# A change to a kernel

A Trainium2 kernel in raw Bass. Each change is traced through the code before it is run; then its result is given, and at the end why.

## The inputs

From the reference program:

~~~python
kernel_name = 'mk_early_fusion_d2_tok_img768_r4_703fcb'
~~~

The reference program's inputs, by name, type and shape:

~~~text
x: float32 [16, 3, 96, 96]
txt: float32 [16, 32, 192]
L0_tok_W: float32 [192, 768]
L0_attn_norm_scale: float32 [192]
L0_attn_norm_bias: float32 [192]
L0_attn_W_attn: float32 [192, 576]
L0_attn_b_attn: float32 [576]
L0_attn_W_proj: float32 [192, 192]
L0_attn_b_proj: float32 [192]
L0_attn_sinks: float32 [12]
L0_attn_rezero: float32 [1]
L0_ffn_Wr: float32 [16, 192]
L0_ffn_W1: float32 [16, 192, 768]
L0_ffn_b1: float32 [16, 768]
L0_ffn_W2: float32 [16, 768, 192]
L0_ffn_b2: float32 [16, 192]
L1_attn_qkv_weight: float32 [576, 192]
L1_attn_qkv_bias: float32 [576]
L1_attn_proj_weight: float32 [192, 192]
L1_attn_proj_bias: float32 [192]
L1_ffn_enc_w: float32 [192, 64]
L1_ffn_enc_b: float32 [64]
L1_ffn_sw_w: float32 [64, 8]
L1_ffn_sw_b: float32 [8]
L1_ffn_w1: float32 [8, 192, 64]
L1_ffn_b1: float32 [8, 64]
L1_ffn_w2: float32 [8, 64, 192]
L1_ffn_b2: float32 [8, 192]
~~~

## The kernel

This version passes the check below. Parts that the changes do not touch are left out, as marked.

~~~python
from contextlib import ExitStack
import concourse.bass as bass
from concourse import mybir
ALU = mybir.AluOpType
ACT = mybir.ActivationFunctionType
F32 = mybir.dt.float32
BF16 = mybir.dt.bfloat16
AX_X = mybir.AxisListType.X
P = 128
B = 16
NPATCH = 36
NTXT = 32
T = NPATCH + NTXT
C = 192
C1 = C - P
HEADS = 12
HD = C // HEADS
SLOT = 32
NG = HEADS // 4
HALF = 6 * T
PF = 6
E0, F0 = 16, 768
E1, R1 = 8, 64
FC = F0 // P
TOK = B * T
TOPK = 2
S = P
NBLK = (TOPK * TOK + E0 * (S - 1)) // S
NPICK = TOPK * B
MAXB = -(-TOK // S)
ROUND = 12582912.0
U32 = mybir.dt.uint32
I32 = mybir.dt.int32
RC = E1 * R1 // P
G4 = 4 * T
EPS = 1e-5
MASKED = -1.0e30
def fusion_kernel(nc, t, out):
    with ExitStack() as ctx:
        def sb(name, shape, dt=F32):
            return ctx.enter_context(nc.sbuf_tensor(name, shape, dt))
        def sem(name):
            return ctx.enter_context(nc.semaphore(name))
        bank = [ctx.enter_context(nc.psum_tensor(f"bank{i}", [P, 512], F32)) for i in range(8)]
# ... lines 45 to 52 left out
        w_tok = sb("w_tok", [P, PF, C])
        qkv_w0 = [sb(f"qkv_w0_{l}", [P, 3 * C]) for l in range(2)]
        qkv_w1 = [sb(f"qkv_w1_{l}", [C1 + 1, 3 * C]) for l in range(2)]
        proj_w = [sb(f"proj_w{l}", [P, NG, C]) for l in range(2)]
        proj_b = [sb(f"proj_b{l}", [T, C]) for l in range(2)]
# ... lines 58 to 73 left out
        xn = sb("xn", [T, C])
        xT0, xT1 = sb("xT0", [P, T]), sb("xT1", [C1 + 1, T])
        v_all = sb("v_all", [T, B, HEADS, HD])
        v_cur = sb("v_cur", [T, HEADS, SLOT])
# ... lines 78 to 141 left out
        (ln_kept, pick_done, count_ps, sort_step, who_ready, rb_set, who_ps, rows_ready, idx_set, xg_ps, xs_sb, hid_ps, hid_sb, who_part,
         blk_ps, ys_done, moe_done) = (sem(x) for x in (
             "ln_kept", "pick_done", "count_ps", "sort_step", "who_ready", "rb_set", "who_ps", "rows_ready", "idx_set", "xg_ps",
             "xs_sb", "hid_ps", "hid_sb", "who_part", "blk_ps", "ys_done", "moe_done"))
        (filled, patch_ps, patch_sb, stats_done, sqrt_done, ln_step, ln_done, xn_done, xT_ps, xT_sb, v_ps, qk_ps, v_sb,
         rope_mul, qk_done, qkT_ps, q_sb, k_sb, s_ps, top_raw, top_done, s_sub, e_done, sink_done, pT_ps, pT_sb, o_ps,
         den_done, rden_done, p_done, v_set, b_added, oT_sb, y_ps, h_done) = (sem(x) for x in (
             "filled", "patch_ps", "patch_sb", "stats_done", "sqrt_done", "ln_step", "ln_done", "xn_done", "xT_ps",
             "xT_sb", "v_ps", "qk_ps", "v_sb", "rope_mul", "qk_done", "qkT_ps", "q_sb", "k_sb", "s_ps", "top_raw",
             "top_done", "s_sub", "e_done", "sink_done", "pT_ps", "pT_sb", "o_ps", "den_done", "rden_done", "p_done",
             "v_set", "b_added", "oT_sb", "y_ps", "h_done"))
# ... lines 153 to 157 left out
        ln_rows = nc.dram_tensor("ln_rows", (TOK, C), F32, kind="Internal").ap()
        y_rows = nc.dram_tensor("y_rows", (TOPK * TOK + NBLK * S, C), F32, kind="Internal").ap()
        consts = [
            (w_tok[:, :, :], t["wtokT"]), (patches[:, :, :, :], t["patchT"]), (ident[:, :], t["ident"]),
            (h[NPATCH:T, :, :], t["txt"].rearrange("b n c -> n b c")),
            (qkv_w0[0][:, :], t["qkv0"][0:P]), (qkv_w1[0][0:C1, :], t["qkv0"][P:C]), (qkv_w1[0][C1:C1 + 1, :], t["bqkv0"]),
            (ln_scale0[:, :], t["nscale"][0:P]), (ln_scale1[:, :], t["nscale"][P:C]),
            (ln_bias0[:, :], t["nbias"][0:P]), (ln_bias1[:, :], t["nbias"][P:C]),
# ... lines 166 to 171 left out
            (tok1[:, :], t["tok1"]), (pad[:, :], t["pad"]),
            (qkv_w0[1][:, :], t["qkv1"][0:P]), (qkv_w1[1][0:C1, :], t["qkv1"][P:C]), (qkv_w1[1][C1:C1 + 1, :], t["bqkv1"]),
            (proj_w[1][:, :, :], t["proj1"]), (proj_b[1][:, :], t["bproj1"].to_broadcast([T, C])),
            (enc_w0[:, :], t["encw"][0:P]), (enc_w1[0:C1, :], t["encw"][P:C]), (enc_w1[C1:C1 + 1, :], t["encb"]),
# ... lines 176 to 179 left out
        FILLS = 9
        ALL_IN = 16 * len(consts)
        def blk(m, k):
            return 2 * m + k, k % 2, m + k // 2 + 1
        def positive(x):
            return not isinstance(x, int) or x > 0
        DEPTH = 5
        def in_flight(s, lag):
            return not isinstance(s, int) or lag <= s < B + lag
        block = ctx.enter_context(nc.Block())
        @block.sync
        def _(sp):
# ... lines 192 to 195 left out
            def expert_of(j):
                e = sp.value_load(expert_i[0:1, bass.ds(j, 1)], min_val=0, max_val=E0 - 1)
                return bass.ds(e, 1)
            def load_first(m, k):
                j, p, u = blk(m, k)
                e = expert_of(j)
                if positive(j - 1):
                    sp.wait_ge(hid_ps, 2 * (j - 1))
                w1 = t["w1"][e, :, :].rearrange("o k f -> (o k) f")
                sp.dma_start(w1a[p][:, :], w1[0:P]).then_inc(w1_in[p], 16)
                sp.dma_start(w1b[p][0:C1, :], w1[P:C]).then_inc(w1_in[p], 16)
                sp.dma_start(w1b[p][C1:C1 + 1, :], t["b1"][e, :]).then_inc(w1_in[p], 16)
            def load_second(m, k):
                j, p, u = blk(m, k)
                e = expert_of(j)
                if positive(j - 1):
                    sp.wait_ge(blk_ps, j - 1)
                    sp.wait_ge(ys_done, j - 1)
                w2 = t["w2"][e, :, :].rearrange("o (c p) n -> (o p) c n", p=P)
                sp.dma_start(w2a[p][:, :, :], w2).then_inc(w2_in[p], 16)
                sp.dma_start(b2a[p][:, :], t["b2"][e, :].to_broadcast([P, C])).then_inc(w2_in[p], 16)
# ... lines 217 to 222 left out
            load_first(0, 3)
            load_second(0, 2)
            with sp.Fori(1, NBLK // 2 - 1) as m:
                for k in range(2):
                    load_first(m, k + 2)
                    load_second(m, k + 1)
            load_second(NBLK // 2 - 1, 1)
            for p in range(2):
                sp.wait_ge(y_out[p], 16 * (NBLK // 2))
            for k in range(TOPK):
                sp.dma_start(yk[k][:, :, :], y_rows[k * TOK:(k + 1) * TOK].rearrange("(b t) c -> t b c", b=B)) \
                    .then_inc(picks_in, 16)
            sp.wait_ge(yout_done, B)
            sp.dma_start(out.rearrange("b n c -> n b c"), yout[:, :, :]).then_inc(out_sent, 16)
            sp.wait_ge(out_sent, 16)
        @block.gpsimd
        def _(pool):
            nc.gpsimd.memset(qk[:, :, :], 0.0).then_inc(filled, 1)
            nc.gpsimd.memset(kT[:, :, :, :], 0.0).then_inc(filled, 1)
            nc.gpsimd.memset(v_cur[:, :, :], 0.0).then_inc(filled, 1)
            nc.gpsimd.memset(xT1[:, :], 1.0).then_inc(filled, 1)
            nc.gpsimd.memset(XT1[:, :], 1.0).then_inc(filled, 1)
            nc.gpsimd.memset(encT[:, :], 1.0).then_inc(filled, 1)
            for p in range(2):
                nc.gpsimd.memset(xs1[p][:, :], 1.0).then_inc(filled, 1)
            nc.gpsimd.memset(ones16[:, :], 1.0).then_inc(filled, 1)
            pool.wait_ge(filled, FILLS)
            pool.wait_ge(const_in, ALL_IN)
            def attention(l):
                base = l * B
                def set_v(b):
                    pool.wait_ge(v_sb, base + b + 1)
                    if positive(base + b):
                        pool.wait_ge(o_ps, base + b)
                    nc.gpsimd.tensor_copy(v_cur[:, :, 0:HD], v_all[:, b, :, :]).then_inc(v_set, 1)
                def add_bias(b):
                    pool.wait_ge(xn_done, 2 * base + b + 1)
                    nc.gpsimd.tensor_tensor(h[:, b, :], h[:, b, :], proj_b[l][:, :], ALU.add).then_inc(b_added, 1)
                def rope_add(b):
                    pool.wait_ge(rope_mul, b + 1)
                    if positive(b):
                        pool.wait_ge(qkT_ps, b)
                    nc.gpsimd.tensor_tensor(qk[:, :, 0:HD], rope_a[:, :, :], rope_b[:, :, :],
                                            ALU.add).then_inc(qk_done, 1)
                def divide(b):
                    pool.wait_ge(rden_done, base + b + 1)
                    if positive(base + b):
                        pool.wait_ge(pT_ps, base + b)
                    nc.gpsimd.tensor_tensor(prob[:, :, :], sc[:, :, :],
                                            rden[:, :].unsqueeze(2).to_broadcast([T, HEADS, T]),
                                            ALU.mult).then_inc(p_done, 1)
                def step(s):
                    if l == 0 and in_flight(s, 1):
                        rope_add(s - 1)
                    if in_flight(s, 3):
                        set_v(s - 3)
                    if in_flight(s, 0):
                        add_bias(s)
                    if in_flight(s, 2):
                        divide(s - 2)
                for s in range(DEPTH + 1):
                    step(s)
                with pool.Fori(DEPTH + 1, B - 1, 2) as s:
                    step(s)
                    step(s + 1)
                for s in range(B, B + DEPTH):
                    step(s)
            pool.wait_ge(rb_set, 1)
            attention(0)
            def add_ln(b):
                pool.wait_ge(xn_done, B + b + 1)
                nc.gpsimd.tensor_tensor(h[:, b, :], h[:, b, :], xn[:, :], ALU.add).then_inc(f_hadd, 1)
                nc.gpsimd.tensor_copy(xn_all[:, b, :], xn[:, :]).then_inc(ln_kept, 1)
            with pool.Fori(0, B) as b:
                add_ln(b)
            def take_waits():
                nc.gpsimd.tensor_tensor(tick[:, :], tok1[0:1, 0:1], tok1[0:1, 0:1], ALU.add)
            def fetch(m, k, n):
                j, p, u = blk(m, k)
                if positive(u - 1):
                    pool.wait_ge(x_in[p], 16 * (u - 1))
                    pool.wait_ge(xg_ps, j - 1)
                pool.wait_ge(rows_ready, 1)
                nc.gpsimd.tensor_copy(idx_in[p][:, :], row_in[:, bass.ds(j, 1)]).then_inc(idx_set, 1)
                pool.wait_ge(idx_set, n)
                pool.wait_ge(ln_stored, 16)
                take_waits()
                nc.gpsimd.indirect_dma_start(xg[p][:, :], None, ln_rows,
                                             bass.IndirectOffsetOnAxis(idx_in[p][:, 0:1], 0)).then_inc(x_in[p], 16)
            def store(m, k, n):
                j, p, u = blk(m, k)
                if positive(u - 1):
                    pool.wait_ge(y_out[p], 16 * (u - 1))
                pool.wait_ge(rows_ready, 1)
                nc.gpsimd.tensor_copy(idx_out[p][:, :], row_out[:, bass.ds(j, 1)]).then_inc(idx_set, 1)
                pool.wait_ge(idx_set, n)
                pool.wait_ge(ys_done, j + 1)
                take_waits()
                nc.gpsimd.indirect_dma_start(y_rows, bass.IndirectOffsetOnAxis(idx_out[p][:, 0:1], 0), ys[p][:, :],
                                             None).then_inc(y_out[p], 16)
            for k in range(4):
                fetch(0, k, k + 1)
            for k in range(2):
                store(0, k, 2 * k + 5)
                fetch(1, k + 2, 2 * k + 6)
            with pool.Fori(1, NBLK // 2 - 2) as m:
                for k in range(2):
                    store(m, k, 4 * m + 2 * k + 5)
                    fetch(m, k + 4, 4 * m + 2 * k + 6)
            for k in range(4):
                store(NBLK // 2 - 2, k, 2 * NBLK - 3 + k)
            attention(1)
            def chunk_marks(g):
                pool.wait_ge(oneT_sb, 4)
                pool.wait_ge(f_y_ps, 4 * g) if positive(g) else None
                nc.gpsimd.tensor_copy(oneTc16[:, :], oneT[:, bass.ds(g * G4, G4)]).then_inc(oneTc_sb, 1)
                nc.gpsimd.tensor_copy(oneTc[:, :], oneT[:, bass.ds(g * G4, G4)]).then_inc(oneTc_sb, 1)
            chunk_marks(0)
            with pool.Fori(1, B // 4) as g:
                chunk_marks(g)
        @block.scalar
        def _(act):
            def sqrt_var(k):
                act.wait_ge(ln_step, 10 * k + 5)
                nc.scalar.activation(lnv[:, 5, :], lnv[:, 4, :], ACT.Sqrt).then_inc(sqrt_done, 1)
            def attention(l):
                base = l * B
                def evac_qk(b):
                    act.wait_ge(qkT_ps, base + b + 1)
                    act.wait_ge(s_ps, 2 * (base + b))
                    nc.scalar.copy(qT[:, :, :], bank[3][:, 0:NG * T]).then_inc(q_sb, 1)
                    for j in range(4):
                        nc.scalar.copy(kT[SLOT * j:SLOT * j + SLOT, :, j, :],
                                       bank[3][SLOT * j:SLOT * j + SLOT, NG * T:2 * NG * T]).then_inc(k_sb, 1)
                def evac_x(b):
                    act.wait_ge(xT_ps, base + (B if l else 0) + b + 1)
                    act.wait_ge(qk_ps, base + b)
                    if l == 0:
                        nc.scalar.activation(xT0[:, :], bank[0][:, 0:T], ACT.Identity, bias=ln_bias0[:, :],
                                             scale=ln_scale0[:, :]).then_inc(xT_sb, 1)
                        nc.scalar.activation(xT1[0:C1, :], bank[0][0:C1, T:2 * T], ACT.Identity, bias=ln_bias1[:, :],
                                             scale=ln_scale1[:, :]).then_inc(xT_sb, 1)
                    else:
                        nc.scalar.copy(xT0[:, :], bank[0][:, 0:T]).then_inc(xT_sb, 1)
                        nc.scalar.copy(xT1[0:C1, :], bank[0][0:C1, T:2 * T]).then_inc(xT_sb, 1)
                def evac_p(b):
                    act.wait_ge(pT_ps, base + b + 1)
                    if positive(base + b):
                        act.wait_ge(o_ps, base + b)
                    nc.scalar.copy(pT[:, 0:6, :], bank[6][0:T, 0:HALF]).then_inc(pT_sb, 1)
                    nc.scalar.copy(pT[:, 6:12, :], bank[7][0:T, 0:HALF]).then_inc(pT_sb, 1)
                def evac_o(b):
                    act.wait_ge(o_ps, base + b + 1)
                    if positive(base + b):
                        act.wait_ge(y_ps, base + b)
                    nc.scalar.copy(oT[:, :, :], bank[2][:, C:C + NG * T]).then_inc(oT_sb, 1)
                def exp(b):
                    act.wait_ge(s_sub, base + b + 1)
                    nc.scalar.activation(sc[:, :, :], sc[:, :, :], ACT.Exp, scale=0.25).then_inc(e_done, 1)
                    if l == 0:
                        nc.scalar.activation(sink_e[:, b, :], sink_e[:, b, :], ACT.Exp,
                                             scale=0.25).then_inc(sink_done, 1)
                def evac_v(b):
                    act.wait_ge(v_ps, base + b + 1)
                    nc.scalar.copy(v_all[:, b, :, 0:HD],
                                   bank[2][0:T, 0:C].rearrange("p (h d) -> p h d", d=HD)).then_inc(v_sb, 1)
                def step(s):
                    if in_flight(s, 4):
                        evac_o(s - 4)
                    if in_flight(s, 0):
                        evac_x(s)
                    if in_flight(s, 3):
                        evac_p(s - 3)
                    if in_flight(s, 0):
                        evac_v(s)
                    if in_flight(s, 1):
                        evac_qk(s - 1)
                    if in_flight(s, 2):
                        exp(s - 2)
                for s in range(DEPTH + 1):
                    step(s)
                with act.Fori(DEPTH + 1, B - 1, 2) as s:
                    step(s)
                    step(s + 1)
                for s in range(B, B + DEPTH):
                    step(s)
            act.wait_ge(filled, FILLS)
            act.wait_ge(const_in, ALL_IN)
            sqrt_var(0)
            attention(0)
            sqrt_var(1)
            def keep_x0(b):
                act.wait_ge(xT_ps, B + b + 1)
                act.wait_ge(f_log_ps, b)
                nc.scalar.copy(xT0[:, :], bank[0][:, 0:T]).then_inc(f_xT_sb, 1)
                nc.scalar.copy(xT1[0:C1, :], bank[0][0:C1, T:2 * T]).then_inc(f_xT_sb, 1)
            keep_x0(0)
            with act.Fori(1, B) as b:
                keep_x0(b)
            act.wait_ge(f_route, 2)
            nc.scalar.activation(r1[:, :, :], r1[:, :, :], ACT.Exp).then_inc(f_exp, 1)
            def keep_block(m, k):
                j, p, u = blk(m, k)
                act.wait_ge(xg_ps, j + 1)
                if positive(j - 1):
                    act.wait_ge(hid_ps, 2 * (j - 1))
                nc.scalar.copy(xs0[p][:, :], bank[0][:, 0:S]).then_inc(xs_sb, 1)
                nc.scalar.copy(xs1[p][0:C1, :], bank[0][0:C1, S:2 * S]).then_inc(xs_sb, 1)
            def gelu_block(m, k):
                j, p, u = blk(m, k)
                if positive(j - 1):
                    act.wait_ge(blk_ps, j - 1)
                act.wait_ge(hid_ps, 2 * j + 1)
                nc.scalar.activation(hb[p][:, 0:4, :].rearrange("p c s -> p (c s)"), bank[1 + 2 * p][:, 0:4 * S],
                                     ACT.Gelu).then_inc(hid_sb, 1)
                act.wait_ge(hid_ps, 2 * j + 2)
                nc.scalar.activation(hb[p][:, 4:6, :].rearrange("p c s -> p (c s)"), bank[2 + 2 * p][:, 0:2 * S],
                                     ACT.Gelu).then_inc(hid_sb, 1)
            keep_block(0, 0)
            keep_block(0, 1)
            gelu_block(0, 0)
            for k in range(1, 3):
                keep_block(0, k + 1)
                gelu_block(0, k)
            with act.Fori(1, NBLK // 2 - 1) as m:
                for k in range(1, 3):
                    keep_block(m, k + 1)
                    gelu_block(m, k)
            gelu_block(NBLK // 2 - 1, 1)
# ... lines 452 to 454 left out
            def keep_x1(b):
                act.wait_ge(xT_ps, 3 * B + b + 1)
                act.wait_ge(f_enc_ps, b)
                nc.scalar.copy(XT0[:, bass.ds(b * T, T)], bank[0][:, 0:T]).then_inc(f_xT_sb, 1)
                nc.scalar.copy(XT1[0:C1, bass.ds(b * T, T)], bank[0][0:C1, T:2 * T]).then_inc(f_xT_sb, 1)
                act.wait_ge(f_enc_ps, b + 1)
                act.wait_ge(f_log_ps, B + b)
                nc.scalar.copy(encT[0:R1, :], bank[1][0:R1, 0:T]).then_inc(f_enc_sb, 1)
# ... lines 463 to 470 left out
            def gelus(g):
                act.wait_ge(f_y_ps, 4 * g) if positive(g) else None
                for c in range(RC):
                    act.wait_ge(f_hid_ps, g * RC + c + 1)
                    nc.scalar.activation(hid[:, c, :], bank[c][:, 0:G4], ACT.Gelu).then_inc(f_hid_sb, 1)
# ... lines 476 to 479 left out
        def _(dve):
            def row_stats(b):
                nc.vector.bn_stats(stats[:, b, :], h[:, b, :]).then_inc(stats_done, 1)
# ... lines 483 to 507 left out
            def normalise(b, n, also=None):
                if n is not None:
                    dve.wait_ge(xT_ps, n)
                nc.vector.tensor_scalar(xn[:, :], h[:, b, :], mean[:, bass.ds(b, 1)], rstd[:, bass.ds(b, 1)],
                                        ALU.subtract, ALU.mult).then_inc(xn_done, 1)
            def attention(l):
                base = l * B
                xbase = 2 * l * B
                def row_max(b):
                    for j in range(2):
                        dve.wait_ge(s_ps, 2 * (base + b) + 1 + j)
                        nc.vector.tensor_reduce(top[:, b, 6 * j:6 * j + 6],
                                                bank[4 + j][0:T, 0:HALF].rearrange("p (h k) -> p h k", k=T),
                                                AX_X, ALU.max).then_inc(top_raw, 1)
                    dve.wait_ge(top_raw, 2 * (base + b + 1))
                    if l == 0:
                        nc.vector.tensor_tensor(top[:, b, :], top[:, b, :], sinks4[:, :], ALU.max).then_inc(top_done, 1)
                        dve.wait_ge(top_done, b + 1)
                        nc.vector.tensor_tensor(sink_e[:, b, :], sinks4[:, :], top[:, b, :], ALU.subtract)
                    if positive(base + b):
                        dve.wait_ge(p_done, base + b)
                    for j in range(2):
                        ins = nc.vector.tensor_tensor(
                            sc[:, 6 * j:6 * j + 6, :], bank[4 + j][0:T, 0:HALF].rearrange("p (h k) -> p h k", k=T),
                            top[:, b, 6 * j:6 * j + 6].unsqueeze(2).to_broadcast([T, 6, T]), ALU.subtract)
                    ins.then_inc(s_sub, 1)
                def rope(b):
                    dve.wait_ge(qk_ps, base + b + 1)
                    x = bank[1][0:T, 0:2 * C].rearrange("p (h d) -> p h d", d=HD)
                    if l == 1:
                        dve.wait_ge(qkT_ps, base + b)
                        nc.vector.tensor_copy(qk[:, :, 0:HD], x).then_inc(rope_mul, 1)
                        return
                    if not isinstance(b, int) or b:
                        dve.wait_ge(qk_done, b)
                    nc.vector.tensor_tensor(rope_a[:, :, :], x, rope_c[:, :].unsqueeze(1).to_broadcast([T, 2 * HEADS, HD]),
                                            ALU.mult)
                    xs = bank[1][0:T, 0:2 * C].rearrange("p (h i two) -> p h i two", i=HD // 2, two=2)
                    nc.vector.tensor_tensor(
                        rope_b[:, :, :].rearrange("p h (i two) -> p h i two", two=2), xs[:, :, :, ::-1],
                        rope_s[:, :].rearrange("p (i two) -> p i two", two=2).unsqueeze(1)
                        .to_broadcast([T, 2 * HEADS, HD // 2, 2]), ALU.mult).then_inc(rope_mul, 1)
                def residual(b):
                    dve.wait_ge(y_ps, base + b + 1)
                    dve.wait_ge(b_added, base + b + 1)
                    y = bank[0][0:T, 2 * T:2 * T + C]
                    if l == 0:
                        nc.vector.scalar_tensor_tensor(h[:, b, :], y, rezero[:, 0:1], h[:, b, :], ALU.mult,
                                                       ALU.add).then_inc(h_done, 1)
                    else:
                        nc.vector.tensor_tensor(h[:, b, :], y, h[:, b, :], ALU.add).then_inc(h_done, 1)
                    dve.wait_ge(h_done, base + b + 1)
                    row_stats(b)
                def row_sum(b):
                    dve.wait_ge(e_done, base + b + 1)
                    nc.vector.tensor_reduce(den[:, :], sc[:, :, :], AX_X, ALU.add).then_inc(den_done, 1)
                    if l == 0:
                        dve.wait_ge(den_done, 2 * b + 1)
                        dve.wait_ge(sink_done, b + 1)
                        nc.vector.tensor_tensor(den[:, :], den[:, :], sink_e[:, b, :], ALU.add).then_inc(den_done, 1)
                        dve.wait_ge(den_done, 2 * b + 2)
                    else:
                        dve.wait_ge(den_done, 2 * B + b + 1)
                    nc.vector.reciprocal(rden[:, :], den[:, :]).then_inc(rden_done, 1)
                def step(s):
                    if in_flight(s, 5):
                        residual(s - 5)
                    if in_flight(s, 1):
                        rope(s - 1)
                    if in_flight(s, 2):
                        row_max(s - 2)
                    if in_flight(s, -1) and positive(s + 1):
                        normalise(s + 1, xbase + s + 1)
                    if in_flight(s, 2):
                        row_sum(s - 2)
                normalise(0, xbase)
                for s in range(DEPTH):
                    step(s)
                with dve.Fori(DEPTH, B - 2, 2) as s:
                    step(s)
                    step(s + 1)
                for s in range(B - 1, B + DEPTH):
                    step(s)
            dve.wait_ge(const_in, ALL_IN)
            dve.wait_ge(filled, FILLS)
            nc.vector.tensor_copy(ident16[:, :], ident[0:T, 0:T])
            nc.vector.tensor_copy(mask16[:, :].rearrange("p (h k) -> p h k", k=T),
                                  mask_in[:, :].unsqueeze(1).to_broadcast([T, 6, T]))
            nc.vector.tensor_copy(tri16[:, :], tri_in[:, :])
            nc.vector.tensor_copy(sel16[:, :, :].rearrange("p c n -> p (c n)"), sel_in[:, :])
            nc.vector.tensor_scalar(proj_b[0][:, :], proj_b[0][:, :], rezero[:, 0:1], None, ALU.mult).then_inc(rb_set, 1)
            nc.vector.tensor_scalar(sinks4[:, :], sinks[:, :], 4.0, None, ALU.mult)
            for i in range(B // 2):
                dve.wait_ge(patch_ps, i + 1)
                nc.vector.tensor_copy(h[0:NPATCH, 2 * i, :], bank[i % 2][0:NPATCH, 0:C])
                nc.vector.tensor_copy(h[0:NPATCH, 2 * i + 1, :], bank[i % 2][64:64 + NPATCH, 0:C]).then_inc(patch_sb, 1)
                dve.wait_ge(patch_sb, i + 1)
                row_stats(2 * i)
                row_stats(2 * i + 1)
            ln(0, B)
            attention(0)
            ln(1, 2 * B)
            normalise(0, B)
            with dve.Fori(1, B) as b:
                dve.wait_ge(ln_kept, b)
                dve.wait_ge(f_hadd, b)
                normalise(b, B + b)
            dve.wait_ge(f_log_ps, B)
            bc = lambda x, n: x.unsqueeze(2).to_broadcast([T, B, n])
            logit0 = bank[2][0:T, 0:B * E0].rearrange("p (b e) -> p b e", e=E0)
            nexp = iota[0:T, 0:E0].unsqueeze(1).to_broadcast([T, B, E0])
            nc.vector.tensor_reduce(rs[0][:, :], logit0, AX_X, ALU.max).then_inc(f_route, 1)
            dve.wait_ge(f_route, 1)
            nc.vector.tensor_tensor(r1[:, :, :], logit0, bc(rs[0][:, :], E0), ALU.subtract).then_inc(f_route, 1)
            dve.wait_ge(f_exp, 1)
            nc.vector.tensor_reduce(rs[1][:, :], r1[:, :, :], AX_X, ALU.add).then_inc(f_route, 1)
            dve.wait_ge(f_route, 3)
            nc.vector.reciprocal(rs[2][:, :], rs[1][:, :]).then_inc(f_route, 1)
            dve.wait_ge(f_route, 4)
            nc.vector.tensor_tensor(r1[:, :, :], r1[:, :, :], bc(rs[2][:, :], E0), ALU.mult).then_inc(f_route, 1)
            cnt = 5
            for k in range(TOPK):
                best = gates[:, k, :]
                dve.wait_ge(f_route, cnt + k)
                nc.vector.tensor_reduce(best, r1[:, :, :], AX_X, ALU.max).then_inc(pick_done, 1)
                dve.wait_ge(pick_done, 5 * k + 1)
                nc.vector.tensor_tensor(r2[:, :, :], r1[:, :, :], bc(best, E0), ALU.is_lt).then_inc(pick_done, 1)
# ... lines 635 to 645 left out
            def link(ins):
                steps[0] += 1
                ins.then_inc(sort_step, 1)
                dve.wait_ge(sort_step, steps[0])
# ... lines 650 to 706 left out
            def finish_block(m, k):
                j, p, u = blk(m, k)
                if positive(u - 1):
                    dve.wait_ge(y_out[p], 16 * (u - 1))
                dve.wait_ge(w2_in[p], 32 * u)
                dve.wait_ge(blk_ps, j + 1)
                nc.vector.tensor_tensor(ys[p][:, :], bank[5 + p][:, 0:C], b2a[p][:, :], ALU.add).then_inc(ys_done, 1)
# ... lines 714 to 720 left out
            def add_picks(b):
                for k in range(TOPK):
                    if k:
                        dve.wait_ge(moe_done, 2 * b + 1)
                    nc.vector.scalar_tensor_tensor(h[:, b, :], yk[k][:, b, :], gates[:, k, bass.ds(b, 1)], h[:, b, :],
                                                   ALU.mult, ALU.add).then_inc(moe_done, 1)
                dve.wait_ge(moe_done, 2 * b + 2)
                row_stats(b)
# ... lines 729 to 755 left out
            def weighted(g):
                for c in range(RC):
                    dve.wait_ge(f_hid_sb, g * RC + c + 1)
                    dve.wait_ge(mask_ps, g * RC + c + 1)
                    if c == 0 and positive(g):
                        dve.wait_ge(f_y_ps, 4 * g)
                    nc.vector.tensor_tensor(gm[:, c, :], hid[:, c, :], bank[4 + c % 2][:, 0:G4],
# ... lines 763 to 772 left out
        @block.tensor
        def _(pe):
            mm = nc.tensor.matmul
            def product(dst, pairs, last):
                for i, (lhsT, rhs) in enumerate(pairs):
                    ins = mm(dst, lhsT, rhs, start=(i == 0), stop=(i == len(pairs) - 1))
                if last is not None:
                    ins.then_inc(last, 1)
            def turn_x(b, n, frees):
                pe.wait_ge(xn_done, n)
                for free, free_at in frees:
                    if not isinstance(free_at, int) or free_at > 0:
                        pe.wait_ge(free, free_at)
                nc.tensor.transpose(bank[0][:, 0:T], xn[:, 0:P], ident[0:T, 0:T])
                nc.tensor.transpose(bank[0][0:C1, T:2 * T], xn[:, P:C], ident[0:T, 0:T]).then_inc(xT_ps, 1)
            def attention(l):
                base = l * B
                def turn_qk(b):
                    if l == 0:
                        pe.wait_ge(qk_done, b + 1)
                    else:
                        pe.wait_ge(rope_mul, base + b + 1)
                    pe.wait_ge(q_sb, base + b)
                    pe.wait_ge(k_sb, 4 * (base + b))
                    for g in range(2 * NG):
                        ins = nc.tensor.transpose(bank[3][:, g * T:(g + 1) * T],
                                                  qk[:, 4 * g:4 * g + 4, :].rearrange("p h d -> p (h d)"),
                                                  ident[0:T, 0:T])
                    ins.then_inc(qkT_ps, 1)
                def turn_p(b):
                    pe.wait_ge(p_done, base + b + 1)
                    pe.wait_ge(pT_sb, 2 * (base + b))
                    for i in range(HEADS):
                        ins = nc.tensor.transpose(bank[6 + i // 6][0:T, (i % 6) * T:(i % 6 + 1) * T], prob[:, i, :],
                                                  ident[0:T, 0:T])
                    ins.then_inc(pT_ps, 1)
                def scores(b):
                    pe.wait_ge(q_sb, base + b + 1)
                    pe.wait_ge(k_sb, 4 * (base + b + 1))
                    pe.wait_ge(s_sub, base + b)
                    parts = [(0, 0, 4, 0), (1, 0, 2, 0), (1, 2, 4, 1), (2, 0, 4, 1)]
                    for g, a, z, half in parts:
                        col = (4 * g + a) * T - half * HALF
                        first = (g, a) in ((0, 0), (1, 2))
                        ins = mm(bank[4 + half][0:T, col:col + (z - a) * T], qT[:, g, :],
                                 kT[:, g, a:z, :].rearrange("p h t -> p (h t)"), start=True, stop=(l == 1),
                                 skip_group_check=True)
                        if l == 0:
                            ins = mm(bank[4 + half][0:T, col:col + (z - a) * T], ident16[:, :],
                                     mask16[:, 0:(z - a) * T], start=False, stop=True, skip_group_check=True)
                        if z * T + 4 * g * T - half * HALF == HALF:
                            ins.then_inc(s_ps, 1)
                def v_product(b):
                    pe.wait_ge(xT_sb, 2 * (base + b + 1))
                    pe.wait_ge(v_sb, base + b)
                    if positive(base + b - 3):
                        pe.wait_ge(oT_sb, base + b - 3)
                    product(bank[2][0:T, 0:C], [(xT0[:, :], qkv_w0[l][:, 2 * C:]), (xT1[:, :], qkv_w1[l][:, 2 * C:])], v_ps)
                def qk_product(b):
                    pe.wait_ge(rope_mul, base + b)
                    product(bank[1][0:T, 0:2 * C], [(xT0[:, :], qkv_w0[l][:, 0:2 * C]), (xT1[:, :], qkv_w1[l][:, 0:2 * C])],
                            qk_ps)
                def project(b):
                    pe.wait_ge(oT_sb, base + b + 1)
                    pe.wait_ge(xT_sb, 2 * (base + (min(b + 5, B) if isinstance(b, int) else b + 5)))
                    if positive(base + b):
                        pe.wait_ge(h_done, base + b)
                    product(bank[0][0:T, 2 * T:2 * T + C], [(oT[:, g, :], proj_w[l][:, g, :]) for g in range(NG)], y_ps)
                def values(b):
                    pe.wait_ge(pT_sb, 2 * (base + b + 1))
                    pe.wait_ge(v_set, base + b + 1)
                    pe.wait_ge(v_sb, base + (min(b + 4, B) if isinstance(b, int) else b + 4))
                    if positive(base + b):
                        pe.wait_ge(oT_sb, base + b)
                    for i in range(HEADS):
                        g, j = i // 4, i % 4
                        ins = mm(bank[2][SLOT * j:SLOT * j + SLOT, C + g * T:C + (g + 1) * T], v_cur[:, i, :], pT[:, i, :],
                                 start=True, stop=True)
                    ins.then_inc(o_ps, 1)
                def step(s):
                    if in_flight(s, 2):
                        scores(s - 2)
                    if in_flight(s, 0):
                        turn_x(s, 2 * l * B + s + 1, [(xT_sb, 2 * (base + s)), (h_done, base + s - 4)])
                    if in_flight(s, 3):
                        turn_p(s - 3)
                    if in_flight(s, 1):
                        turn_qk(s - 1)
                    if in_flight(s, 0):
                        v_product(s)
                    if in_flight(s, 0):
                        qk_product(s)
                    if in_flight(s, 4):
                        project(s - 4)
                    if in_flight(s, 3):
                        values(s - 3)
                for s in range(DEPTH + 1):
                    step(s)
                with pe.Fori(DEPTH + 1, B - 1, 2) as s:
                    step(s)
                    step(s + 1)
                for s in range(B, B + DEPTH):
                    step(s)
            pe.wait_ge(const_in, ALL_IN)
            pe.wait_ge(filled, FILLS)
            for i in range(B // 2):
                if i >= 2:
                    pe.wait_ge(patch_sb, i - 1)
                product(bank[i % 2][0:100, 0:C], [(patches[:, c, i, 0:100], w_tok[:, c, :]) for c in range(PF)], patch_ps)
            pe.wait_ge(patch_sb, B // 2)
            attention(0)
            def route0(b):
                pe.wait_ge(f_xT_sb, 2 * (b + 1))
                product(bank[2][0:T, bass.ds(b * E0, E0)], [(xT0[:, :], router0[:, :]), (xT1[0:C1, :], router1[:, :])], f_log_ps)
            turn_x(0, B + 1, [(h_done, B)])
            with pe.Fori(1, B) as b:
                route0(b - 1)
                turn_x(b, B + b + 1, [(f_xT_sb, 2 * b)])
            route0(B - 1)
            pe.wait_ge(pick_done, 11)
            pe.wait_ge(f_xT_sb, 2 * B)
            picks = picks16[:, :, :].rearrange("p b e -> p (b e)")
            product(bank[0][0:T, 0:B * E0], [(tri16[:, :], picks)], None)
            product(bank[1][0:T, 0:B * E0], [(ones16[:, :], picks)], count_ps)
            pe.wait_ge(who_ready, 2)
            names = named[:, :, :, :].rearrange("p i x j -> p i (x j)")
            mm(bank[2][:, 0:2 * NBLK], in_hot[:, 0, :], names[:, 0, :], start=True, stop=False, skip_group_check=True)
            with pe.Fori(1, NPICK) as i:
                mm(bank[2][:, 0:2 * NBLK], in_hot[:, bass.ds(i, 1), :].rearrange("p o s -> p (o s)"),
                   names[:, bass.ds(i, 1), :].rearrange("p o s -> p (o s)"), start=False, stop=True,
                   skip_group_check=True).then_inc(who_part, 1)
            pe.wait_ge(who_part, NPICK - 1)
            pe.nop().then_inc(who_ps, 1)
            def turn_block(m, k):
                j, p, u = blk(m, k)
                pe.wait_ge(x_in[p], 16 * u)
                if positive(j):
                    pe.wait_ge(xs_sb, 2 * j)
                nc.tensor.transpose(bank[0][:, 0:S], xg[p][:, 0:P], ident[:, :])
                nc.tensor.transpose(bank[0][0:C1, S:2 * S], xg[p][:, P:C], ident[:, :]).then_inc(xg_ps, 1)
            def hidden_block(m, k):
                j, p, u = blk(m, k)
                pe.wait_ge(w1_in[p], 48 * u)
                pe.wait_ge(xs_sb, 2 * j + 2)
                if positive(j - 1):
                    pe.wait_ge(hid_sb, 2 * (j - 1))
                for c in range(FC):
                    cols = slice(c * P, (c + 1) * P)
                    product(bank[1 + 2 * p + c // 4][:, (c % 4) * S:(c % 4 + 1) * S],
                            [(w1a[p][:, cols], xs0[p][:, :]), (w1b[p][:, cols], xs1[p][:, :])],
                            hid_ps if c in (3, FC - 1) else None)
            def down_block(m, k):
                j, p, u = blk(m, k)
                pe.wait_ge(w2_in[p], 32 * u)
                pe.wait_ge(hid_sb, 2 * j + 2)
                if positive(j - 1):
                    pe.wait_ge(ys_done, j - 1)
                product(bank[5 + p][:, 0:C], [(hb[p][:, c, :], w2a[p][:, c, :]) for c in range(FC)], blk_ps)
            turn_block(0, 0)
            turn_block(0, 1)
# ... lines 933 to 946 left out
            def encode(b):
                pe.wait_ge(f_xT_sb, 2 * B + 2 * (b + 1))
                pe.wait_ge(f_enc_sb, b) if not isinstance(b, int) or b else None
                cols = bass.ds(b * T, T)
                product(bank[1][0:R1, 0:T], [(enc_w0[:, :], XT0[:, cols]), (enc_w1[:, :], XT1[:, cols])], f_enc_ps)
            def route1(b):
                pe.wait_ge(f_enc_sb, b + 1)
                product(bank[2][0:T, bass.ds(b * E1, E1)], [(encT[:, :], sw_w[:, :])], f_log_ps)
            turn_x(0, 3 * B + 1, [(h_done, 2 * B)])
            encode(0)
# ... lines 957 to 972 left out
            def dense(g):
                cols = bass.ds(g * G4, G4)
                for c in range(RC):
                    pe.wait_ge(f_hid_sb, g * RC)
                    product(bank[c][:, 0:G4], [(f1_w0[:, c * P:(c + 1) * P], XT0[:, cols]),
                                               (f1_w1[:, c * P:(c + 1) * P], XT1[:, cols])], f_hid_ps)
                pe.wait_ge(oneTc_sb, 2 * (g + 1))
                for c in range(RC):
                    pe.wait_ge(gm_done, g * RC + max(c - 1, 0))
                    product(bank[4 + c % 2][:, 0:G4], [(sel16[:, c, :], oneTc16[:, :])], mask_ps)
                pe.wait_ge(gm_done, (g + 1) * RC)
                for j in range(4):
                    pe.wait_ge(yout_done, 4 * g + max(j - 1, 0))
                    tok = slice(j * T, (j + 1) * T)
                    product(bank[6 + j % 2][0:T, 0:C], [(gm[:, c, tok], f1_w2[:, c, :]) for c in range(RC)]
                            + [(oneTc[:, tok], f1_b2[:, :])], f_y_ps)
            dense(0)
# ... lines 990 to 999 left out
    def slots(w):
        r = np.zeros((NG, 4, SLOT, C), w.dtype)
        r[:, :, :HD] = w.reshape(NG, 4, HD, C)
        return f(r.reshape(NG, P, C).transpose(1, 0, 2))
# ... lines 1004 to 1036 left out
def kernel(**inputs):
# ... lines 1038 to 1043 left out
    for name, a in data.items():
        arrays[f"in_{name}_dram"] = a
        aps[name] = nc.dram_tensor(f"in_{name}_dram", a.shape, _mybir.dt.from_np(a.dtype), kind="ExternalInput").ap()
    out = nc.dram_tensor("out_0_dram", (B, T, C), F32, kind="ExternalOutput").ap()
# ... lines 1048 to 1051 left out
~~~

## The check

Each version is built for the chip and then run in the instruction-level simulator with its race detector on. The run must end, and the outputs must be finite and agree with the reference within bounds. A version can fail by a data race, a semaphore race, a deadlock, NaN or inf, wrong values, a read of memory that it has not written, or a refusal by the build. The simulator fills memory that was never written with NaN and refuses most reads of bytes that still belong to an earlier tile.

## Change 1, to the kernel above

~~~diff
--- before.py
+++ after.py
@@ -272,14 +272,14 @@
                                             rden[:, :].unsqueeze(2).to_broadcast([T, HEADS, T]),
                                             ALU.mult).then_inc(p_done, 1)
                 def step(s):
-                    if l == 0 and in_flight(s, 1):
-                        rope_add(s - 1)
+                    if in_flight(s, 3):
+                        divide(s - 3)
                     if in_flight(s, 3):
                         set_v(s - 3)
                     if in_flight(s, 0):
                         add_bias(s)
-                    if in_flight(s, 2):
-                        divide(s - 2)
+                    if l == 0 and in_flight(s, 0):
+                        rope_add(s)
                 for s in range(DEPTH + 1):
                     step(s)
                 with pool.Fori(DEPTH + 1, B - 1, 2) as s:
@@ -356,7 +356,7 @@
                                        bank[3][SLOT * j:SLOT * j + SLOT, NG * T:2 * NG * T]).then_inc(k_sb, 1)
                 def evac_x(b):
                     act.wait_ge(xT_ps, base + (B if l else 0) + b + 1)
-                    act.wait_ge(qk_ps, base + b)
+                    act.wait_ge(v_ps, base + b)
                     if l == 0:
                         nc.scalar.activation(xT0[:, :], bank[0][:, 0:T], ACT.Identity, bias=ln_bias0[:, :],
                                              scale=ln_scale0[:, :]).then_inc(xT_sb, 1)
@@ -388,15 +388,15 @@
                                    bank[2][0:T, 0:C].rearrange("p (h d) -> p h d", d=HD)).then_inc(v_sb, 1)
                 def step(s):
                     if in_flight(s, 4):
-                        evac_o(s - 4)
+                        evac_p(s - 4)
                     if in_flight(s, 0):
                         evac_x(s)
-                    if in_flight(s, 3):
-                        evac_p(s - 3)
+                    if in_flight(s, 4):
+                        evac_o(s - 4)
+                    if in_flight(s, 1):
+                        evac_qk(s - 1)
                     if in_flight(s, 0):
                         evac_v(s)
-                    if in_flight(s, 1):
-                        evac_qk(s - 1)
                     if in_flight(s, 2):
                         exp(s - 2)
                 for s in range(DEPTH + 1):
@@ -570,16 +570,16 @@
                         dve.wait_ge(den_done, 2 * B + b + 1)
                     nc.vector.reciprocal(rden[:, :], den[:, :]).then_inc(rden_done, 1)
                 def step(s):
+                    if in_flight(s, 3):
+                        row_sum(s - 3)
                     if in_flight(s, 5):
                         residual(s - 5)
-                    if in_flight(s, 1):
-                        rope(s - 1)
                     if in_flight(s, 2):
                         row_max(s - 2)
-                    if in_flight(s, -1) and positive(s + 1):
+                    if in_flight(s, 0):
+                        rope(s)
+                    if in_flight(s + 1, 0):
                         normalise(s + 1, xbase + s + 1)
-                    if in_flight(s, 2):
-                        row_sum(s - 2)
                 normalise(0, xbase)
                 for s in range(DEPTH):
                     step(s)
@@ -822,16 +822,16 @@
                                      mask16[:, 0:(z - a) * T], start=False, stop=True, skip_group_check=True)
                         if z * T + 4 * g * T - half * HALF == HALF:
                             ins.then_inc(s_ps, 1)
+                def qk_product(b):
+                    pe.wait_ge(xT_sb, 2 * (base + b + 1))
+                    pe.wait_ge(rope_mul, base + b)
+                    product(bank[1][0:T, 0:2 * C], [(xT0[:, :], qkv_w0[l][:, 0:2 * C]), (xT1[:, :], qkv_w1[l][:, 0:2 * C])],
+                            qk_ps)
                 def v_product(b):
-                    pe.wait_ge(xT_sb, 2 * (base + b + 1))
                     pe.wait_ge(v_sb, base + b)
                     if positive(base + b - 3):
                         pe.wait_ge(oT_sb, base + b - 3)
                     product(bank[2][0:T, 0:C], [(xT0[:, :], qkv_w0[l][:, 2 * C:]), (xT1[:, :], qkv_w1[l][:, 2 * C:])], v_ps)
-                def qk_product(b):
-                    pe.wait_ge(rope_mul, base + b)
-                    product(bank[1][0:T, 0:2 * C], [(xT0[:, :], qkv_w0[l][:, 0:2 * C]), (xT1[:, :], qkv_w1[l][:, 0:2 * C])],
-                            qk_ps)
                 def project(b):
                     pe.wait_ge(oT_sb, base + b + 1)
                     pe.wait_ge(xT_sb, 2 * (base + (min(b + 5, B) if isinstance(b, int) else b + 5)))
@@ -854,18 +854,18 @@
                         scores(s - 2)
                     if in_flight(s, 0):
                         turn_x(s, 2 * l * B + s + 1, [(xT_sb, 2 * (base + s)), (h_done, base + s - 4)])
-                    if in_flight(s, 3):
-                        turn_p(s - 3)
+                    if in_flight(s, 4):
+                        values(s - 4)
                     if in_flight(s, 1):
                         turn_qk(s - 1)
                     if in_flight(s, 0):
+                        qk_product(s)
+                    if in_flight(s, 0):
                         v_product(s)
-                    if in_flight(s, 0):
-                        qk_product(s)
                     if in_flight(s, 4):
                         project(s - 4)
                     if in_flight(s, 3):
-                        values(s - 3)
+                        turn_p(s - 3)
                 for s in range(DEPTH + 1):
                     step(s)
                 with pe.Fori(DEPTH + 1, B - 1, 2) as s:
~~~

### Trace

1. Hunks in order.
- Pool `step`: `divide` moves from lag 2 to lag 3 and goes first; `rope_add` moves from lag 1 to lag 0 and goes last. Touches `prob`, `sc`, `rden`, `qk`, `rope_a/b`; `p_done`, `qk_done`.
- `evac_x`: the wait `qk_ps >= base+b` becomes `v_ps >= base+b`. Touches `xT0`, `xT1`, bank 0.
- Act `step`: new order evac_p(s-4), evac_x(s), evac_o(s-4), evac_qk(s-1), evac_v(s), exp(s-2); `evac_p` goes from lag 3 to 4.
- DVE `step`: row_sum(s-3), residual(s-5), row_max(s-2), rope(s), normalise(s+1); the guard becomes `in_flight(s + 1, 0)`.
- PE helpers: the `xT_sb` wait moves from `v_product` to `qk_product`.
- PE `step`: scores(s-2), turn_x(s), values(s-4), turn_qk(s-1), qk_product(s), v_product(s), project(s-4), turn_p(s-3). Banks 0 to 7.

2. Pool, l=0, step 6: divide(3), set_v(3), add_bias(6), rope_add(6). divide(3) waits `rden_done >= 4`, from row_sum(3) first in DVE step 6, and `pT_ps >= 3`, from turn_p(2) at the end of PE step 5. set_v(3) waits `v_sb >= 4` (Act step 3) and `o_ps >= 3`, from values(2) in PE step 6. rope_add(6) waits `rope_mul >= 7`, from rope(6) in DVE step 6, and `qkT_ps >= 6`, from turn_qk(5) in PE step 6. All producers need their own chains, followed below.

3. Is `sc` overwritten before its readers finish? DVE step 6 runs row_sum(3), then row_max(4), which waits `p_done >= 4`, i.e. divide(3) finished reading `sc` and `rden`. divide(3) needs row_sum(3), which stands earlier on DVE. No cycle, and exp(4) writes `sc` only after `s_sub >= 5`. The next reciprocal, row_sum(4) in step 7, follows that `p_done` wait, so `rden` is free. With the old lag of 2 left on only one of the two engines this would fail; both moved.

4. `xT0/xT1`: evac_x(b) overwrites what qk_product(b-1) and v_product(b-1) read. `v_ps` is incremented by the last matmul of v_product(b-1), now later than qk_product(b-1). The Trainium skill's TensorE page states that MATMULs start and complete in program order, so `v_ps >= b` covers both products. At l=1, b=0 the wait is 16, already met; `xT_ps >= 33` comes from a turn_x issued after route0(15), the last reader of `xT0` by then, so that read is finished too.

5. Act step 6: evac_p(2) waits `pT_ps >= 3` (PE step 5) and `o_ps >= 2` (values(1), PE step 5). evac_x(6) waits `xT_ps >= 7` (turn_x(6), PE step 6) and `v_ps >= 6` (PE step 5). evac_o(2) waits `o_ps >= 3` (values(2), PE step 6) and `y_ps >= 2` (project(1), step 5). evac_qk(5) waits `qkT_ps >= 6` and `s_ps >= 10` (scores(4), PE step 6). evac_v(6) waits `v_ps >= 7`. exp(4) waits `s_sub >= 5`, row_max(4) in DVE step 6. The order matches the PE order.

6. PE step 6. scores(4): `q_sb >= 5`, `k_sb >= 20` from evac_qk(4) in Act step 5; `s_sub >= 4` from DVE step 5. turn_x(6): `xn_done >= 7` from normalise(6) ending DVE step 5; `xT_sb >= 12`; `h_done >= 2` from residual(1), DVE step 6, itself fed by project(1) and preceded by row_sum(3), which needs exp(3) in Act step 5. values(2): `pT_sb >= 6` from evac_p(2), which stands before evac_x(6) on Act and needs nothing of PE step 6; `v_set >= 3` from Pool step 5; `v_sb >= 6` from evac_v(5); `oT_sb >= 2` from Act step 5. turn_qk(5): `qk_done >= 6` from rope_add(5), Pool step 5. qk_product(6): `xT_sb >= 14`, `rope_mul >= 6`. v_product(6): `v_sb >= 6`, `oT_sb >= 3` from evac_o(2), which needs only values(2) and earlier work. project(2): `oT_sb >= 3`, `xT_sb >= 14`, `h_done >= 2`. turn_p(3): `p_done >= 4`, `pT_sb >= 6`. Every wait points to an earlier step or to an earlier place of this step, so no circle closes.

7. DVE step 6 with rope(6): `qk_ps >= 7` from PE step 6; `qk_done >= 6` from Pool step 5, so `rope_a/b` are free. At l=1, rope(b) waits `qkT_ps >= 16+b`, from turn_qk(b-1), before qk_product(b) in the same PE step; `qk` is free. normalise(7) waits `xT_ps >= 7`, turn_x(6). Good.

8. Bank 2, shared by `v` (columns 0:192) and `o` (192:396). The skill's PSUM page makes bank × quadrant the unit of collision. values(2) waits `v_sb >= 6`: evac_v(5), the last read before it, is over. The next v_product(6) waits `oT_sb >= 3`: evac_o(2) is over. values(3) in step 7 waits `v_sb >= 7`, so evac_v(6) is over. In the prologue, v_product(3) has `positive(0)` false and no `o` exists yet; v_product(4) waits `oT_sb >= 1` for evac_o(0), after values(0) in the same step. The old thresholds fit the new lag exactly.

9. Bank 0: project(2) in step 6 waits `xT_sb >= 14`, so evac_x(6) is over. turn_x(7) waits `h_done >= 3`, so residual(2) has read the projection. Bank 1: qk_product waits `rope_mul`. Bank 3: turn_qk waits `q_sb`, `k_sb`. Banks 4 and 5: scores waits `s_sub`. Banks 6 and 7: turn_p(4) waits `pT_sb >= 8`, evac_p(3).

10. Single buffers: evac_p(b) waits `o_ps >= b` for `pT`; set_v(b) the same for `v_cur`; divide(b) waits `pT_ps >= b` for `prob`; evac_o(b) waits `y_ps >= b` for `oT`. These are tied to block numbers, and the lag shift leaves them exact.

11. Does dropping `xT_sb` from `v_product` expose a read? In every step qk_product(s) comes immediately before it on PE with `xT_sb >= 2(base+s+1)`, so the queue has already passed that wait.

12. Loop ends. Pool, Act, PE: ints 0..5, `Fori(6, 15, 2)` gives 6..15, then 16..20. DVE: 0..4, `Fori(5, 14, 2)` gives 5..14, then 15..20. Guard at s=14 symbolic: normalise(15); at s=15 `in_flight(16, 0)` is false. Step 18 holds row_sum(15), divide(15), turn_p(15); step 19 evac_p(15), values(15), evac_o(15), project(15); step 20 residual(15). values(12..15) wait `v_sb >= base+16` through `min`; project(12..15) wait `xT_sb >= 2(base+16)`. Each is reached.

13. Prologue, step 4: values(0) waits `v_sb >= 4` (evac_v(3), Act step 3) and `pT_sb >= 2`; evac_p(0) has no `o_ps` wait. project(0) waits `xT_sb >= 10`, evac_x(4), whose `v_ps >= 4` came in step 3. The start runs.

14. Layer boundary: route0(0) writes bank 2 after project(15), which waited `oT_sb >= 16`; turn_x(0, 17) waits `h_done >= 16`. At l=1 qk_product(0) is now the first product and carries the same `xT_sb >= 34` wait that v_product had. The MoE tail on banks 1 and 2 is partly left out, but the wait in front of both products is no weaker.

15. Weighing: lags, waits and thresholds agree on all four engines; no operand or shape is new, and each semaphore keeps its producers. The riskiest new overlap is v_product(s) beside evac_o(s-4) in bank 2, closed by `pe.wait_ge(oT_sb, base + b - 3)`; next is the reuse of `xT0`, closed by `act.wait_ge(v_ps, base + b)`. The forecast is a pass.

Verdict before the run: it passes the check (chance of passing: 93 in 100).

### Result

The version passed the check.

## Why change 1 passed

A near version failed with a data race:

~~~text
RaceCondition: Single-core race (core 0)
WRITE(xT0) without proper synchronization with prior op READ(xT0) which is PE instruction #51, but this WRITE is only synchronized with PE instructions through #50.
Prior Instruction I-2773 :  PE Matmult wait:S[rope_mul]>=0 out=[dt.float32@bank1_set:[[512, 68], [1, 384]]] in=[dt.float32@qkv_w0_0_set:[[576, 128], [1, 384]], dt.float32@xT0_set:[[68, 128], [1, 68]]] start_tensor_calc=True stop_tensor_calc=False tile_size=(128, 128) tile_position=(0, 0) 
[cut]
~~~

From that version to this one:

~~~diff
--- before.py
+++ after.py
@@ -357,5 +357,5 @@
                 def evac_x(b):
                     act.wait_ge(xT_ps, base + (B if l else 0) + b + 1)
-                    act.wait_ge(qk_ps, base + b)
+                    act.wait_ge(v_ps, base + b)
                     if l == 0:
                         nc.scalar.activation(xT0[:, :], bank[0][:, 0:T], ACT.Identity, bias=ln_bias0[:, :],
@@ -824,9 +824,9 @@
                             ins.then_inc(s_ps, 1)
                 def qk_product(b):
+                    pe.wait_ge(xT_sb, 2 * (base + b + 1))
                     pe.wait_ge(rope_mul, base + b)
                     product(bank[1][0:T, 0:2 * C], [(xT0[:, :], qkv_w0[l][:, 0:2 * C]), (xT1[:, :], qkv_w1[l][:, 0:2 * C])],
                             qk_ps)
                 def v_product(b):
-                    pe.wait_ge(xT_sb, 2 * (base + b + 1))
                     pe.wait_ge(v_sb, base + b)
                     if positive(base + b - 3):
~~~

With `qk_product(s)` now issued ahead of `v_product(s)`, the easiest thing to break was the first read of `xT0` and `xT1` on PE. `pe.wait_ge(xT_sb, 2 * (base + b + 1))` now stands in `qk_product`. It holds PE until both `evac_x(b)` writes have finished, and `v_product` follows it on the same queue.

The near version kept that wait in `v_product`, so `qk_product` waited only for `rope_mul`. Its message shows this: instruction #51 is a Matmult into `bank1` from `qkv_w0_0` and `xT0`, with `wait:S[rope_mul]>=0`, which is `qk_product(0)`. The unordered WRITE of `xT0` is likely the one in `evac_x(0)`. It is ordered through #50, likely the transpose that increments `xT_ps`, while the read at #51 waited for nothing from Act. The rule comes from the message and the code: a consumer on another engine needs a wait that covers its producer, standing before the consumer on its own queue.

The other difference, `act.wait_ge(v_ps, base + b)`, guards the reuse of `xT0` against `v_product(b-1)`. The `xT_ps` wait already covers that reuse, because `turn_x(b)` follows `v_product(b-1)` on PE and the skill's TensorE page has MATMULs complete in program order. A version with only this line changed back was not run.

On a chip. No chip run of this version is shown, and a pass in the simulator leaves that open.

The trace in hindsight. The forecast was right. Step 11 decided it, with step 4 for the reuse of `xT0`: the first product in each step carries the `xT_sb` wait.

Step 3 is false in "With the old lag of 2 left on only one of the two engines this would fail". With `divide(s - 2)` on Pool and `row_sum(s - 3)` on DVE, Pool step 6 waits for `row_sum(4)` in DVE step 7. DVE step 6 waits on Pool for `p_done >= 4` and `qk_done >= 6`, both from Pool step 5, and for `b_added >= 2`, from Pool step 1, so no circle forms (not run).

The other counts checked agree with the code. The result settles the simulator-side doubts about bank 2, the `sc` reuse and the loop ends. Step 14 leaned partly on left-out MoE lines.

To carry over. When two consumers of one buffer are swapped on an engine queue, check that the wait for the buffer's producer stands before whichever now comes first, and that the buffer's next writer waits for whichever now comes last.
